# A change to a kernel

A Trainium2 kernel in raw Bass. Each change is traced through the code before it is run; then its result is given, and at the end why.

## The kernel

This version passes the check below. Parts that the changes do not touch are left out, as marked.

~~~python
from contextlib import ExitStack
import numpy as np
import concourse.bass as bass
from concourse import mybir
F32 = mybir.dt.float32
I32 = mybir.dt.int32
U8 = mybir.dt.uint8
ALU = mybir.AluOpType
ACT = mybir.ActivationFunctionType
AX = mybir.AxisListType
D = 128
B = 2
T = 512
N = B * T
NT = N // 128
TB = T // 128
SK = 77
# ... lines 18 to 25 left out
        dict(layer=2, nsub=2, nh=8, scale=8 ** -0.5),
        dict(layer=3, nsub=2, nh=4, scale=128 ** -0.5)]
# ... lines 28 to 36 left out
WIDE0 = 32 * NG
def chunk0(g, c):
# ... lines 39 to 49 stand in the diff
SEL = T // 8
# ... lines 51 to 58 stand in the diff
NS = len(TURNS) * PAIRS
def tiles_done(n):
    r, i = divmod(n, len(TURNS))
    return TB * r + (1, 2, 4)[i]
RING = [("pair", 0), ("turn", 0), ("pair", 1)]
# ... lines 64 to 67 left out
def ring_banks(kind, n):
    at = 2 * (RING.index((kind, n)) % 2)
# ... lines 70 to 93 left out
BANK7 = [("tokens", 1)] + [f for n in sorted(FILL) for f in FILL[n] if f] + [("spread", 7)]
def fill(n, k):
    return FILL.get(n, (None, None, None))[k]
TURNED_BANK = [None, (4, 5, 7, 5, 7)]
# ... lines 98 to 103 stand in the diff
    return dict(wide=1, keys=1, k_placed=1, values=B, v_placed=B)
def copied(a, u, j):
# ... lines 106 to 115 left out
def columns(*widths):
    at, out = 0, {}
# ... lines 118 to 128 left out
COLS = columns(("g", 8), ("lq1", 4), ("lk1", 4), ("lq2", 4), ("lk2", 4), ("subln", 1), ("bp", 1),
# ... lines 130 to 132 left out
def constants():
# ... lines 134 to 178 left out
    place = 512.0 + np.arange(T)[:, None]
# ... lines 180 to 182 left out
def build(nc, A, out):
    with ExitStack() as ctx:
        sems = {}
        def S(name):
            if name not in sems:
                sems[name] = ctx.enter_context(nc.semaphore(name))
            return sems[name]
        def sb(name, shape, dt=F32):
            return ctx.enter_context(nc.sbuf_tensor(name, shape, dt))
        PS = ctx.enter_context(nc.psum_tensor("PS", [128, 8, 512], F32))
# ... lines 193 to 198 left out
        ctxf = ctxr[:].rearrange("p b k -> p (b k)")
        wa = sb("wa", [128, 4, 4, 128])
        wa0, wa1, wa2, wa3 = (wa[:, n] for n in range(4))
        wqk0 = sb("wqk0", [128, 2, 4 * WIDE0])
        wf1 = sb("wf1", [128, 3, 128])
# ... lines 204 to 218 left out
        mask3f = sb("mask3", [128, N])
        mask3 = mask3f[:].bitcast(I32)
        def C(name, p=128):
            lo, hi = CONST[name]
            return cst[0:p, lo:hi]
# ... lines 224 to 226 left out
        def V(name, p=128, j=None):
            lo, hi = COLS[name]
            return cols[0:p, lo:hi] if j is None else cols[0:p, lo + j:lo + j + 1]
        def R(name):
# ... lines 231 to 236 stand in the diff
        h = [hp[:, b, 1:T + 1] for b in range(B)]
        tg = sb("tg", [128, 8])
        small = sb("small", [128, 16])
# ... lines 240 to 263 left out
        OT = sb("OT", [128, B, 2, T])
        G = OT[:].rearrange("p b z t -> p b (z t)")
        qf = OT[:, 0]
        den = sb("den", [128, 4, T])
# ... lines 268 to 270 left out
        att = sb("att", [128, B, T])
        rms = sb("rms", [128, B, 64])
        rmsr = sb("rmsr", [128, B, TB, 16])
        yb = sb("yb", [128, B, T])
# ... lines 275 to 281 left out
        r8t = sb("r8t", [128, 10, 8])
# ... lines 283 to 285 left out
        GC = [[OT[:, b, n, :] for n in range(2)] for b in range(B)]
        destb = sq[:].rearrange("p b t -> p (b t)")
        gateb = xc[:].rearrange("p b t -> p (b t)")
# ... lines 289 to 297 left out
        QK = [wmoe[:, r * 2 * T:(r + 1) * 2 * T].rearrange("p (j t) -> p j t", j=2) for r in range(2)]
# ... lines 299 to 368 left out
        def arrived(eng, *names):
            for n in sorted({lot[name] for name in names}):
                eng.wait_ge(S(f"loaded_{n}"), 16 * len(loads[n]))
# ... lines 372 to 378 left out
        xb = [x[:, b * T:(b + 1) * T] for b in range(B)]
        @block.tensor
        def _(pe):
            def mm(o, l, r, start=True, stop=True):
                return nc.tensor.matmul(o, l, r, start=start, stop=stop, skip_group_check=True)
            def keep_clock(bank, *widths):
                for w in widths:
                    mm(PS[:, bank, 0:w], ident, cst[:, 0:w])
            def ln_centre(i, b):
                if i > 0:
                    pe.wait_ge(S(f"x_ready_{b}"), i)
# ... lines 390 to 395 stand in the diff
            def layernorm(i):
                for part in (ln_centre, ln_variance):
# ... lines 398 to 419 left out
            def attention0():
                def query(u, bank):
                    s = u % 4
                    mm(PS[0:WIDE0, bank, :], wqk0[:, 0, s * WIDE0:(s + 1) * WIDE0], h[u // 4]).then_inc(S("st_query"), 1)
# ... lines 424 to 461 left out
                def turn(b):
                    pe.wait_ge(S("l0_rms_done"), b + 1)
                    for t in range(TB):
                        last = nc.tensor.transpose(PS[:, 7, t * 128:(t + 1) * 128], ot0[:, b, t, 0:128], ident)
# ... lines 466 to 471 stand in the diff
                for b in range(B):
                    ln_variance(0, b)
                arrived(pe, "ctx", "wa0")
                pe.wait_ge(S("l0_widened"), 4)
# ... lines 476 to 481 stand in the diff
                        c0, m = chunk0(0, c)
                        last = mm(PS[0:m, 6, (2 * b + c) * 128:(2 * b + c) * 128 + 128], ctxr[:, b, c0:c0 + m], wa0[:, 2, :])
# ... lines 484 to 487 left out
                pe.wait_ge(S("ln_h_1"), 1)
# ... lines 489 to 505 left out
                for u in range(NU):
# ... lines 507 to 527 left out
                    if u > 0:
                        if u + 1 < NU:
                            pe.wait_ge(S("st_added"), u + 2)
                        else:
                            pe.wait_ge(S("st_y_placed"), 1)
# ... lines 533 to 537 left out
                ln_centre(1, 0)
                keep_clock(2, 512)
# ... lines 540 to 549 stand in the diff
            def scores2(u, tiles):
# ... lines 551 to 564 left out
            def attention(a, i, w):
# ... lines 566 to 603 left out
                def turn(b):
                    pe.wait_ge(s_("o_taken"), nsub * (b + 1))
                    if b == 1:
                        pe.wait_ge(s_("y_placed"), 1)
                    for t in range(TB):
                        last = nc.tensor.transpose(PS[:, 7, t * 128:(t + 1) * 128], OT[:, b, 0, t * 128:(t + 1) * 128],
                                                   ident)
# ... lines 611 to 616 stand in the diff
                    yield lambda: project(b)
# ... lines 618 to 621 left out
                for u in range(len(units)):
# ... lines 623 to 637 left out
                    if units[u][0] == 1 and u + 1 < len(units):
# ... lines 639 to 648 stand in the diff
                    if s == 0:
                        pe.wait_ge(S(f"ln_h_{b}"), 7)
                    mm(PS[:, bank, :], WIDE[2][:, 0, s * 128:(s + 1) * 128], h[b]).then_inc(S("st_query"), 1)
                def scores(u, half):
                    b, s = divmod(u, 2)
                    pe.wait_ge(S("st_q_placed"), FIRST["q_placed"] + u + 1)
                    if u or half:
                        pe.wait_ge(S("st_max"), FIRST["max"] + 2 * u + half)
# ... lines 657 to 678 left out
                def weigh(u):
                    b, s = divmod(u, 2)
                    pe.wait_ge(S("st_exps"), FIRST["exps"] + 2 * u + 2)
                    if u:
                        pe.wait_ge(S("st_taken"), FIRST["taken"] + u)
# ... lines 684 to 686 left out
                def turn_sums(u):
                    pe.wait_ge(S("st_o_placed"), FIRST["o_placed"] + u + 1)
                    for t in range(TB):
                        last = nc.tensor.transpose(PS[:, SUM_BANK, t * 128:(t + 1) * 128], oT3[:, t * 128:(t + 1) * 128], ident)
                    last.then_inc(S("st_turned_sums"), 1)
                def turn(b):
                    pe.wait_ge(S("st_taken"), FIRST["taken"] + 2 * (b + 1))
# ... lines 694 to 714 stand in the diff
                query(3, SUM_BANK)
# ... lines 716 to 747 stand in the diff
                    for t in range(TB):
                        n = b * TB + t
                        nc.tensor.transpose(PS[:, 4 + b, t * 128:(t + 1) * 128], h[b][:, t * 128:(t + 1) * 128], ident)
# ... lines 751 to 756 stand in the diff
                pe.wait_ge(S("moe_prefix"), 1)
                mm(PS[:, 7, 0:64], C("tri"), rt[:, 3, :], stop=False)
                mm(PS[:, 7, 0:64], C("ones"), rt[:, 4, :], start=False).then_inc(S("moe_cum"), 1)
                arrived(pe, "rows", "wa1")
# ... lines 761 to 784 left out
                last.then_inc(S("moe_slots"), 1)
                for t in range(NT):
                    last = nc.tensor.transpose(PS[:, 6 + t // 4, (t % 4) * 128:(t % 4) * 128 + 128],
                                               r8t[:, 6, t:t + 1].to_broadcast([128, 128]), ident)
# ... lines 789 to 794 stand in the diff
                    if e >= 2:
# ... lines 796 to 820 left out
            def between():
                def lin_query(b):
                    pe.wait_ge(S(f"ln_h_{b}"), 3)
                    mm(PS[:, 4 + 2 * b, :], wa1[:, 0, :], h[b]).then_inc(S("between"), 1)
# ... lines 825 to 829 left out
                def lin_project(b):
                    pe.wait_ge(S("lin_att"), b + 1)
                    mm(PS[:, 4 + 2 * b, :], wa1[:, 3, :], att[:, b, :]).then_inc(S("between"), 1)
                def mixed(b, n, bank):
                    pe.wait_ge(S("wmix"), 4)
                    pe.wait_ge(S(f"ln_h_{b}"), 4)
                    mm(PS[:, bank, :], wmix[:, 2 * n, :], h[b], stop=False)
                    mm(PS[:, bank, :], wmix[:, 2 * n + 1, :], hp[:, b, 0:T], start=False).then_inc(S("between"), 1)
# ... lines 838 to 843 stand in the diff
                combine(2, 1)
                ln_variance(2, 0)
                combine(3, 1)
                combine(4, 1)
# ... lines 848 to 875 stand in the diff
                mix_values(1, 4)
                scores2(0, (2, 3))
                ln_centre(4, 1)
                ln_variance(4, 1)
                query2(1, 0, 4)
                query2(1, 1, 5)
            def experts():
# ... lines 883 to 894 left out
                def downs(n):
# ... lines 896 to 899 left out
                        return
# ... lines 901 to 906 stand in the diff
                        pe.wait_ge(S("ex_summed"), n - 7)
# ... lines 908 to 911 left out
                def logits(b):
                    for t in range(TB):
                        n = b * TB + t
# ... lines 915 to 921 stand in the diff
                pe.wait_ge(S("ln_h_1"), 6)
# ... lines 923 to 932 left out
            def final_layer():
                arrived(pe, "const3", "wd")
                def prepare(r):
                    b, p = divmod(r, 4)
                    at = ring_banks("pair", r).start
# ... lines 938 to 943 left out
                def tokens(b):
# ... lines 945 to 957 left out
                def scores(n):
# ... lines 959 to 965 left out
                    at, to = ring_banks("turn", n).start, 0
# ... lines 967 to 972 left out
                def turn(n):
                    pe.wait_ge(S("d_exps"), 2 * tiles_done(n))
                    if n == 0:
                        pe.wait_ge(S("ln_h_1"), 8)
                        pe.wait_ge(S("sp_work"), 2)
                    else:
                        pe.wait_ge(S("d_turned"), n)
                    blocks = sum(t + 1 for t in TURNS[n % 3])
                    for z in range(2):
                        for c in range(blocks):
                            last = nc.tensor.transpose(PS[:, 4 + z, c * 128:(c + 1) * 128],
                                                       PR[n % 3][:, z, c * 128:(c + 1) * 128], ident)
                    last.then_inc(S("d_groups"), 1)
# ... lines 986 to 1093 left out
                def filler(f):
# ... lines 1095 to 1100 left out
                    elif kind == "spread":
                        spread(n)
                    else:
# ... lines 1104 to 1118 stand in the diff
                pe.wait_ge(S("sp_htok"), 1)
                values(0, 6)
# ... lines 1121 to 1124 left out
                pe.wait_ge(S("ln_h_1"), 8)
# ... lines 1126 to 1155 left out
        def _(act):
            A_ = nc.scalar.activation
# ... lines 1158 to 1164 stand in the diff
                A_(xc[:, b, :], xc[:, b, :], ACT.Exp, scale=-0.5).then_inc(S(f"ln_rstd_{b}"), 1)
            def norm(i, b):
                ln_squares(i, b)
                ln_root(i, b)
# ... lines 1169 to 1173 left out
            def bias(name, s):
                at = COLS[name][0] - COLS["bq2"][0] + s
# ... lines 1176 to 1194 left out
            def attention(a, i):
# ... lines 1196 to 1200 left out
                def project(b):
                    act.wait_ge(s_("projected"), b + 1)
                    A_(yb[:, b, :], PS[:, 7, :], ACT.Identity, bias=small[:, 11 + a:12 + a]).then_inc(s_("y_placed"), 1)
# ... lines 1204 to 1212 left out
                for u, (b, s) in enumerate(units):
# ... lines 1214 to 1224 left out
                    if s == nsub - 1:
                        todo += [nothing]
                        todo += [lambda b=b: project(b)]
# ... lines 1228 to 1233 stand in the diff
                def place(u, bank):
                    act.wait_ge(S("st_query"), FIRST["query"] + u + 1)
                    A_(QA[:, u, :], PS[:, bank, :], ACT.Identity, bias=bias("bq3", u % 2)).then_inc(S("st_q_placed"), 1)
                def weights(u):
                    act.wait_ge(S("st_turned_scores"), FIRST["turned_scores"] + u + 1)
                    for g in (0, 2):
                        A_(PX[u % 2][0:SK, g:g + 2, :], PS[0:SK, KEY_BANKS[g]:KEY_BANKS[g] + 2, :], ACT.Exp,
                           scale=ATTN[2]["scale"]).then_inc(S("st_exps"), 1)
# ... lines 1242 to 1260 stand in the diff
                    nc.scalar.copy(QA0[:, u, :], PS[0:WIDE0, bank, :]).then_inc(S("st_q_placed"), 1)
                def weights(u, c):
                    for g in range(NG):
                        m = chunk0(g, c)[1]
                        act.wait_ge(S("st_turned_scores"), 6 * u + 3 * c + g + 1)
                        A_(P0[3 * c + g][0:m, :], PS[0:m, 3 + g, :], ACT.Exp, scale=0.5).then_inc(S("st_exps"), 1)
# ... lines 1267 to 1271 left out
                def project(b):
                    act.wait_ge(S("st_projected"), b + 1)
                    A_(yb[:, b, :], PS[:, 7, :], ACT.Identity, bias=V("bp")).then_inc(S("st_y_placed"), 1)
# ... lines 1275 to 1282 left out
                A_(small[:, 2:4], small[:, 0:2], ACT.Exp).then_inc(S("gates"), 1)
# ... lines 1284 to 1288 left out
                for u in range(4 * B):
# ... lines 1290 to 1295 left out
                    if u == 7:
                        project(0)
# ... lines 1298 to 1306 stand in the diff
                                   PS[:, 4 + b, :].rearrange("p (t f) -> p t f", t=TB)).then_inc(S("moe_htok"), 1)
                act.wait_ge(S("moe_diff"), 1)
                A_(rt[:, 2, :], rt[:, 1, :], ACT.Exp).then_inc(S("moe_exp"), 1)
# ... lines 1310 to 1312 left out
                A_(kf[:], PS[0:SK, 6, 0:256].rearrange("p (b f) -> p b f", b=B), ACT.Relu, scale=8 ** -0.5).then_inc(S("lin_kf"), 1)
# ... lines 1314 to 1317 left out
                act.wait_ge(S("moe_slots"), 1)
                for k in range(2):
                    nc.scalar.copy(destb[:, k * 512:(k + 1) * 512], PS[:, 4 + k, :]).then_inc(S("moe_bcopied"), 1)
                act.wait_ge(S("moe_slots"), 2)
                for k in range(2):
                    nc.scalar.copy(gateb[:, k * 512:(k + 1) * 512], PS[:, 6 + k, :]).then_inc(S("moe_bcopied"), 1)
                for e in range(E):
# ... lines 1325 to 1327 left out
                    A_(hid[:, e % 2, :], PS[:, 4 + e % 2, :], ACT.Gelu_apprx_tanh).then_inc(S("moe_gelu"), 1)
                act.preload_act_table_set(ROOTS)
            def between():
                def lin_shares(b):
                    act.wait_ge(S("between"), product("den", b))
                    link(A_(xc[:, b, :], PS[:, 2 * b + 1, :], ACT.Ln, bias=C("tiny")))
                    A_(xc[:, b, :], xc[:, b, :], ACT.Exp, scale=-1.0).then_inc(S("lin_rec"), 1)
                def lin_project(b):
                    act.wait_ge(S("between"), product("project", b))
                    A_(yb[:, b, :], PS[:, 4 + 2 * b, :], ACT.Identity, bias=V("bo1")).then_inc(S("lin_y"), 1)
                def mix_gate(b, bank):
                    act.wait_ge(S("between"), product("r", b))
# ... lines 1340 to 1359 stand in the diff
                mix_gate(1, 7)
# ... lines 1361 to 1364 left out
                ln_root(4, 1)
                weights2(0, 2)
                weights2(0, 3)
# ... lines 1368 to 1374 stand in the diff
                    act.wait_ge(S("ex_up"), n + 1)
# ... lines 1376 to 1382 left out
            def final_layer():
                def pair(r):
                    if r >= 2:
                        act.wait_ge(S("d_scores"), 2 * TB * (r - 1))
                    at = ring_banks("pair", r).start
# ... lines 1388 to 1394 left out
                def tokens(b):
# ... lines 1396 to 1401 left out
                def exps(n):
# ... lines 1403 to 1409 left out
                    for k, t in enumerate(TURNS[i]):
                        for z in range(2):
                            A_(PR[n % 3][:, z, to:to + (t + 1) * 128],
                               PS[:, ring_banks("turn", n).start + z, to:to + (t + 1) * 128], ACT.Exp,
                               bias=mxd[:, n % 2, k, z:z + 1],
# ... lines 1415 to 1426 left out
                def sparse(b, s):
# ... lines 1428 to 1439 left out
                    elif s == "swapped":
                        act.wait_ge(S("sp_product"), made(b, s))
                        A_(sps[:, 0, :], PS[64:128, 7, 0:8], ACT.Exp, scale=-1.0).then_inc(S("sp_gate"), 1)
                def soft(b):
                    act.wait_ge(S("sp_diff"), b + 1)
                    A_(spp, sdiff, ACT.Exp, scale=HP ** -0.5).then_inc(S("sp_p"), 1)
# ... lines 1446 to 1451 left out
                        sparse(*f)
# ... lines 1453 to 1461 stand in the diff
                values(0, 1, 6)
# ... lines 1463 to 1489 left out
        def _(dve):
            link = Chain(dve, "dve_own")
# ... lines 1492 to 1498 stand in the diff
            def residual(b, gate):
                v.scalar_tensor_tensor(xb[b], yb[:, b, :], tg[:, gate:gate + 1], xb[b], ALU.mult,
                                       ALU.add).then_inc(S(f"x_ready_{b}"), 1)
            def context(a):
# ... lines 1503 to 1505 left out
                if a == 2:
                    dve.wait_ge(S("l3_set"), 2)
# ... lines 1508 to 1514 left out
                for b in range(B):
                    dve.wait_ge(s_("values"), before(a, "values") + b + 1)
                    for z in range(2):
# ... lines 1518 to 1522 left out
                        at = (n % 4) * 128 + z * 64
# ... lines 1524 to 1540 left out
            def attention(a, i, layer):
# ... lines 1542 to 1556 left out
                def place(b):
                    dve.wait_ge(s_("turned"), b + 1)
                    v.tensor_copy(att[:, b, :], PS[:, 7, :]).then_inc(s_("att_done"), 1)
# ... lines 1560 to 1589 left out
            def attention3():
# ... lines 1591 to 1598 left out
                def add_max(u):
                    dve.wait_ge(S("st_max_turned"), FIRST["max_turned"] + u + 1)
                    v.tensor_tensor(QA[:, u, :], QA[:, u, :], PS[:, MAX_BANK, :], ALU.add).then_inc(S("st_added"), 1)
                def take(u):
                    b, z = divmod(u, 2)
                    dve.wait_ge(S("st_turned_sums"), FIRST["turned_sums"] + u + 1)
# ... lines 1605 to 1607 left out
                    v.tensor_tensor(dst.rearrange("p t (g f) -> p t g f", g=4), o[:, :, :, 0:16],
# ... lines 1609 to 1619 stand in the diff
                add_max(0)
                maxima(1, 0)
# ... lines 1622 to 1638 stand in the diff
                    for s in range(4):
                        at = (s % 2) * 154 + b * SK
# ... lines 1641 to 1645 left out
                def values():
                    dve.wait_ge(S("pool_set"), POOL_SET["first"])
                    vm = C("vmask0", CUT).rearrange("p (c f) -> p c f", c=2)
                    for b in range(B):
                        for c in range(2):
                            m = chunk0(0, c)[1]
                            at = (2 * b + c) * 128
# ... lines 1653 to 1699 left out
                def place(b):
                    dve.wait_ge(S("st_turned"), b + 1)
                    v.tensor_scalar(att[:, b, :], PS[:, 7, :], small[:, 5:6], None, ALU.mult).then_inc(S("st_att_done"), 1)
                def add(b):
                    dve.wait_ge(S("st_y_placed"), b + 1)
                    residual(b, 0)
# ... lines 1706 to 1711 stand in the diff
                    dve.wait_ge(S("gates"), 2)
                    link(v.tensor_tensor(small[:, 4:5], small[:, 3:4], small[:, 2:3], ALU.subtract))
                    link(v.tensor_scalar(small[:, 4:5], small[:, 4:5], -LAMBDA_INIT, None, ALU.add))
                    link(v.tensor_scalar(small[:, 5:6], V("subln"), 1.0 - LAMBDA_INIT, None, ALU.mult))
# ... lines 1716 to 1721 stand in the diff
                maxima(0, 0)
# ... lines 1723 to 1757 left out
            def moe():
# ... lines 1759 to 1771 left out
                ins.then_inc(S("moe_prefix"), 1)
# ... lines 1773 to 1778 stand in the diff
                link(v.tensor_tensor(rt[:, 7, :], C("slot0"), rt[:, 3, :], ALU.mult))
                link(v.tensor_reduce(r8t[:, 3, :], v3(rt[:, 7, :]), AX.X, ALU.add))
                link(v.tensor_scalar(r8t[:, 4, :], r8t[:, 2, :], float(CAP), 4096.0, ALU.is_gt, ALU.mult))
# ... lines 1782 to 1784 left out
                for t in range(NT):
# ... lines 1786 to 1789 left out
                    v.tensor_scalar(G[:, t % 2, :], pool_iota[:], r8t[:, 5, t:t + 1], None,
                                    ALU.is_equal).then_inc(S("moe_G"), 1)
                dve.wait_ge(S("moe_gathered"), NT)
                for k in range(2):
# ... lines 1794 to 1813 stand in the diff
                    v.tensor_scalar(qf[:, b, :], qf[:, b, :], 0.0, 1e-6, ALU.max, ALU.add).then_inc(S("lin_qf"), 1)
                def lin_divide(b):
                    dve.wait_ge(S("lin_rec"), b + 1)
                    dve.wait_ge(S("between"), product("num", b))
                    v.tensor_tensor(att[:, b, :], PS[:, 2 * b, :], xc[:, b, :], ALU.mult).then_inc(S("lin_att"), 1)
                def lin_add(b):
                    dve.wait_ge(S("lin_y"), b + 1)
                    residual(b, 1)
                def mix_square(b, bank):
                    dve.wait_ge(S("between"), product("k", b))
                    link(v.tensor_scalar(att[:, b, :], PS[:, bank, :], 0.0, None, ALU.max))
                    v.tensor_tensor(att[:, b, :], att[:, b, :], att[:, b, :], ALU.mult).then_inc(S("mix_k2"), 1)
                def mix_add(b, bank):
                    dve.wait_ge(S("between"), product("v", b))
                    dve.wait_ge(S("mix_gate"), b + 1)
                    link(v.scalar_tensor_tensor(yb[:, b, :], PTB[:, 4 + b, :], 1.0, PS[:, bank, :], ALU.add, ALU.mult))
                    v.scalar_tensor_tensor(xb[b], yb[:, b, :], small[:, 14:15], xb[b], ALU.mult,
                                           ALU.add).then_inc(S(f"x_ready_{b}"), 1)
# ... lines 1832 to 1836 left out
                ln_scale(2, 0)
                place_tokens(6, 1)
                lin_features(0)
# ... lines 1840 to 1855 stand in the diff
                mix_add(1, 4)
                masked2(0, 2)
                ln_scale(4, 1)
                masked2(0, 3)
            def experts():
# ... lines 1861 to 1888 left out
                for n in range(4, 20):
# ... lines 1890 to 1893 left out
                    for t in range(TB):
                        at = (b * TB + t) * 8 + e
# ... lines 1896 to 1905 left out
            def final_layer():
# ... lines 1907 to 1924 left out
                def rope_queries():
                    first = QK[0][:, 0, :]
# ... lines 1927 to 1943 left out
                def norm(r):
                    b, q = divmod(r, 4)
                    dve.wait_ge(S("d_spread"), r + 1)
                    dve.wait_ge(S("d_taken"), r + 1)
                    v.tensor_tensor(AVT[:, b, q, :], AVT[:, b, q, :], PS[:, 7, :], ALU.mult).then_inc(S("d_normed"), 1)
# ... lines 1949 to 1953 left out
                def one_hots(b, *tiles):
                    for t in tiles:
                        at = t * 16 + b * 8
# ... lines 1957 to 2029 left out
                def last_add(b, bank):
                    dve.wait_ge(S("last_y"), b + 1)
                    v.scalar_tensor_tensor(xb[b], PS[:, bank, :], tg[:, 7:8], xb[b], ALU.mult,
                                           ALU.add).then_inc(S(f"x_ready_{b}"), 1)
                def filler(f):
                    if f is None or f[0] == "values":
                        return
                    if f[0] == "spread":
                        norm(f[1])
# ... lines 2039 to 2046 stand in the diff
                        maxima(n + 1)
# ... lines 2048 to 2054 left out
                    if n == 4:
                        v.tensor_scalar(wk, wk, -BIG, None, ALU.is_equal).then_inc(S("sp_selected"), 1)
# ... lines 2057 to 2073 left out
            v.tensor_reduce(small[:, 0:1], small[:, 8:12], AX.X, ALU.add).then_inc(S("lam_dots"), 1)
            dve.wait_ge(S("lam_dots"), 1)
            link(v.tensor_tensor(small[:, 8:12], V("lq2"), V("lk2"), ALU.mult))
            v.tensor_reduce(small[:, 1:2], small[:, 8:12], AX.X, ALU.add).then_inc(S("lam_dots"), 1)
# ... lines 2078 to 2087 left out
        def _(pool):
# ... lines 2089 to 2176 left out
            g.tensor_copy(mask3f[:], mask3).then_inc(S("pool_set"), 1)
            for z in range(2):
                pool.wait_ge(S("pool_set"), POOL_SET["mask3"] + z)
                g.memset(den[64 * z + ROT:64 * z + 64], 0.0).then_inc(S("pool_set"), 1)
            pool.wait_ge(S("pool_set"), POOL_SET["last"])
            pool.wait_ge(S("x_ready_0"), 2)
            g.memset(mxn3, 0.0).then_inc(S("l3_set"), 1)
# ... lines 2184 to 2186 left out
            pool.wait_ge(S("pool_set"), POOL_SET["cleared"])
            for j in range(2):
# ... lines 2189 to 2194 stand in the diff
    A = {}
    A["xT"] = i["x"].reshape(N, D).T
# ... lines 2197 to 2258 left out
~~~

## The check

Each version is built for the chip and then run in the instruction-level simulator with its race detector on. The run must end, and the outputs must be finite and agree with the reference within bounds. A version can fail by a data race, a semaphore race, a deadlock, NaN or inf, wrong values, a read of memory that it has not written, or a refusal by the build. The simulator fills memory that was never written with NaN and refuses most reads of bytes that still belong to an earlier tile.

## Change 1, to the kernel above

~~~diff
--- before.py
+++ after.py
@@ -39,11 +39,13 @@
     return (c * CUT, min(CUT, GK - c * CUT))
 PREFETCHED = (1, 5, 7)
 def spread_bank(i, b):
-    return {(7, 1): 4, (3, 1): 7, (4, 1): 7}.get((i, b), 2 * b + 1)
+    return {(7, 1): 4, (4, 1): 7}.get((i, b), 2 * b + 1)
 def centre_bank(i, b):
     if b and i in PREFETCHED:
         return 5
-    return 6 if (i, b) in ((3, 1), (4, 1)) else 2 * b
+    return {(3, 0): 5, (3, 1): 7, (4, 1): 6}.get((i, b), 2 * b)
+CENTRED_BIAS = {(1, 1): 8, (3, 0): 9, (3, 1): 9, (5, 1): 10}
+CENTRED = dict(first=1, all=5)
 NHD = 8
 HP = 64
 ROT = 32
@@ -51,8 +53,8 @@
 def made(b, s):
     return SPARSE.index((b, s)) + 1
 PAIRS = B * NHD // 2
-BETWEEN = [("query", 0), ("den", 0), ("num", 0), ("project", 0), ("query", 1), ("k", 0), ("den", 1), ("num", 1),
-           ("r", 0), ("v", 0), ("project", 1), ("k", 1), ("r", 1), ("v", 1)]
+BETWEEN = [("query", 0), ("den", 0), ("num", 0), ("project", 0), ("k", 0), ("query", 1), ("r", 0), ("den", 1),
+           ("num", 1), ("v", 0), ("project", 1), ("k", 1), ("r", 1), ("v", 1)]
 def product(name, b):
     return BETWEEN.index((name, b)) + 1
 TURNS = [(3,), (2,), (0, 1)]
@@ -98,6 +100,7 @@
 DVE_CHUNKS = [None, (0,)]
 ROW_BANKS, MAX_BANK, SUM_BANK, KEY_BANKS = (0, 1), 2, 3, (4, 5, 6, 7)
 NU3 = 4
+PROJECT_BANKS = (2, 6)
 FIRST = dict(query=8, q_placed=8, scores=16, max=16, max_turned=8, added=8, turned_scores=48, exps=48, weighed=8,
              o_placed=8, turned_sums=8, taken=8, turned=2, att_done=2, projected=2, y_placed=2)
 def signals(c):
@@ -231,6 +234,7 @@
             lo, hi = ROWS[name]
             return rows[0:1, lo:hi]
         ident = C("ident")
+        WC = [wa0[:, 0, :]] + [ctxf[:, 128 * n:128 * n + 128] for n in range(3)]
         sq = sb("sq", [128, B, T])
         xc = sb("xc", [128, B, T])
         hp = sb("hp", [128, B, T + 1])
@@ -390,6 +394,12 @@
                 elif b == 0:
                     arrived(pe, "xT", "const")
                 mm(PS[:, centre_bank(i, b), :], C("center"), xb[b]).then_inc(S(f"ln_centered_{b}"), 1)
+            def join_x(i, b):
+                if i > 1:
+                    pe.wait_ge(S(f"x_ready_{b}"), i - 1)
+                mm(PS[:, centre_bank(i, b), :], C("center"), xb[b], stop=False)
+            def join_att(i, b):
+                mm(PS[:, centre_bank(i, b), :], WC[i // 2], att[:, b, :], start=False).then_inc(S(f"ln_centered_{b}"), 1)
             def ln_variance(i, b):
                 pe.wait_ge(S(f"ln_sq_{b}"), i + 1)
                 mm(PS[:, spread_bank(i, b), :], C("mean"), sq[:, b, :]).then_inc(S(f"ln_var_{b}"), 1)
@@ -466,6 +476,8 @@
                     last.then_inc(S("st_turned"), 1)
                 def project(b):
                     pe.wait_ge(S("st_att_done"), b + 1)
+                    if b == 1:
+                        join_att(1, 1)
                     mm(PS[:, 7, :], wa0[:, 3, :], att[:, b, :]).then_inc(S("st_projected"), 1)
                 for b in range(B):
                     ln_centre(0, b)
@@ -476,6 +488,7 @@
                 for s in range(4):
                     last = mm(PS[0:WIDE0, 4 + s // 2, (s % 2) * 154:(s % 2) * 154 + 154],
                               wqk0[:, 1, s * WIDE0:(s + 1) * WIDE0], ctxr[:, :, 0:SK])
+                last = mm(PS[:, 4, 400:401], C("center"), V("bp"))
                 last.then_inc(S("l0_keys"), 1)
                 for b in range(B):
                     for c in range(2):
@@ -540,10 +553,9 @@
                 ln_variance(1, 0)
                 keep_clock(2, 512, 512)
                 turn(1)
-                keep_clock(2, 512)
+                pe.wait_ge(S("centred"), CENTRED["first"])
+                join_x(1, 1)
                 project(1)
-                keep_clock(2, 512, 512)
-                pe.wait_ge(S("st_y_placed"), B)
             def query2(b, n, bank):
                 pe.wait_ge(S(f"ln_h_{b}"), 5)
                 mm(PS[:, bank, :], WIDE[1][:, 0, n * 128:(n + 1) * 128], h[b]).then_inc(S("at_query"), 1)
@@ -611,6 +623,8 @@
                     last.then_inc(s_("turned"), 1)
                 def project(b):
                     pe.wait_ge(s_("att_done"), b + 1)
+                    if b == 1:
+                        join_att(i + 1, 1)
                     mm(PS[:, 7, :], w[:, 3, :], att[:, b, :]).then_inc(s_("projected"), 1)
                 def ending(b):
                     yield lambda: turn(b)
@@ -639,10 +653,10 @@
                         step()
                 ln_centre(i + 1, 0)
                 step()
+                join_x(i + 1, 1)
                 ln_variance(i + 1, 0)
                 while todo:
                     step()
-                pe.wait_ge(s_("y_placed"), B)
             def attention3():
                 def query(u, bank):
                     b, s = divmod(u, 2)
@@ -694,21 +708,19 @@
                     if b == 0:
                         pe.wait_ge(S("st_added"), FIRST["added"] + NU3)
                     else:
-                        pe.wait_ge(S("st_y_placed"), FIRST["y_placed"] + 1)
+                        pe.wait_ge(S("x_ready_0"), 7)
                     for t in range(TB):
                         last = nc.tensor.transpose(PS[:, MAX_BANK, t * 128:(t + 1) * 128], OT[:, b, 0, t * 128:(t + 1) * 128],
                                                    ident)
                     last.then_inc(S("st_turned"), 1)
-                def project(b):
-                    pe.wait_ge(S("st_att_done"), FIRST["att_done"] + b + 1)
-                    mm(PS[:, MAX_BANK, :], wa3[:, 3, :], att[:, b, :]).then_inc(S("st_projected"), 1)
                 layernorm(6)
                 pe.wait_ge(S("at_k_placed"), 2)
                 query(0, 4)
-                query(1, 5)
+                query(1, 7)
                 pe.wait_ge(S("l3_set"), 2 + 5)
                 pe.wait_ge(S("pool_set"), POOL_SET["last"])
                 pe.wait_ge(S("l3_set"), 2 + 5 + 1)
+                pe.wait_ge(S("ln_h_1"), 7)
                 scores(0, 0)
                 query(2, 6)
                 scores(0, 1)
@@ -716,32 +728,37 @@
                 turn_max(0)
                 scores(1, 0)
                 for u in range(NU3):
+                    if u == 3:
+                        turn(0)
                     turned_scores(u)
                     if u + 1 < NU3:
                         scores(u + 1, 1)
+                    if u == 3:
+                        pe.wait_ge(S("st_att_done"), FIRST["att_done"] + 1)
+                        join_att(7, 0)
                     if u > 0:
                         turn_sums(u - 1)
                     if u + 1 < NU3:
                         turn_max(u + 1)
                     if u + 2 < NU3:
                         scores(u + 2, 0)
+                    if u == 2:
+                        pe.wait_ge(S("l3_set"), 8 + 2)
+                        join_x(7, 0)
                     if u == 3:
-                        turn(0)
-                        keep_clock(ROW_BANKS[0], 512)
-                        project(0)
+                        project3(0)
                     weigh(u)
-                ln_centre(7, 0)
+                ln_variance(7, 0)
                 turn_sums(NU3 - 1)
-                ln_variance(7, 0)
+                pe.wait_ge(S("l3_set"), 8 + 4)
+                join_x(7, 1)
                 turn(1)
-                keep_clock(KEY_BANKS[0], 512)
-                project(1)
+            def project3(b):
+                mm(PS[:, PROJECT_BANKS[b], :], wa3[:, 3, :], att[:, b, :]).then_inc(S("st_projected"), 1)
             def moe():
                 arrived(pe, "rw0")
                 for b in range(B):
-                    if b == 0:
-                        ln_centre(1, 1)
-                    else:
+                    if b == 1:
                         ln_variance(1, 1)
                         keep_clock(2, 512, 512)
                     pe.wait_ge(S(f"ln_h_{b}"), 2)
@@ -751,6 +768,7 @@
                         last = mm(PS[:, 6, n * 8:n * 8 + 8], h[b][:, t * 128:(t + 1) * 128], rw0[:, 0:8])
                     last.then_inc(S("moe_logits"), 1)
                 pe.wait_ge(S("moe_htok"), 2)
+                pe.wait_ge(S("st_y_placed"), B)
                 context(1, wa2, "bv2")
                 pe.wait_ge(S("at_k_placed"), 1)
                 keep_clock(0, 512)
@@ -789,6 +807,8 @@
                 last.then_inc(S("moe_slots"), 1)
                 arrived(pe, "w1", "w2")
                 pe.wait_ge(S("at_v_placed"), 4)
+                mm(PS[:, 3, 256:257], C("center"), V("bo1"))
+                mm(PS[:, 3, 257:258], C("center"), small[:, 12:13]).then_inc(S("moe_slots"), 1)
                 pe.wait_ge(S("moe_ein"), 2)
                 pe.wait_ge(S("moe_bcopied"), 4)
                 def up(e):
@@ -838,6 +858,7 @@
                 def mix_values(b, bank):
                     pe.wait_ge(S("mix_k2"), b + 1)
                     mm(PS[:, bank, :], wf1[:, 2, :], att[:, b, :]).then_inc(S("between"), 1)
+                pe.wait_ge(S("centred"), CENTRED["all"])
                 combine(0, 1)
                 combine(1, 1)
                 ln_centre(2, 0)
@@ -848,28 +869,33 @@
                 lin_query(0)
                 combine(5, 1)
                 lin_sums(0)
+                join_x(3, 0)
                 combine(6, 1)
                 combine(7, 1)
+                pe.wait_ge(S("lin_att"), 1)
+                join_att(3, 0)
+                ln_centre(2, 1)
+                ln_variance(3, 0)
                 lin_project(0)
-                ln_centre(2, 1)
-                ln_centre(3, 0)
                 ln_variance(2, 1)
-                ln_variance(3, 0)
-                keep_clock(5, 512)
+                arrived(pe, "wf1")
+                pe.wait_ge(S("lin_y"), 1)
+                mixed(0, 1, 4)
                 lin_query(1)
-                arrived(pe, "wf1")
-                mixed(0, 1, 4)
+                mixed(0, 0, 0)
                 lin_sums(1)
-                mixed(0, 0, 0)
                 mix_values(0, 1)
+                join_x(3, 1)
+                pe.wait_ge(S("lin_att"), 2)
+                join_att(3, 1)
                 lin_project(1)
                 ln_centre(4, 0)
-                ln_centre(3, 1)
+                ln_variance(3, 1)
                 ln_variance(4, 0)
-                ln_variance(3, 1)
                 pe.wait_ge(S("at_k_placed"), 1)
                 query2(0, 0, 4)
                 query2(0, 1, 5)
+                pe.wait_ge(S("lin_y"), 2)
                 mixed(1, 1, 6)
                 scores2(0, (0, 1))
                 mixed(1, 0, 7)
@@ -901,6 +927,7 @@
                     pe.wait_ge(S("ex_act"), n + 1)
                     if n == 4:
                         pe.wait_ge(S("ex_prod"), 4)
+                        pe.wait_ge(S("at_y_placed"), B)
                     if n == 6:
                         pe.wait_ge(S("ex_sig"), 1)
                     if n >= 8:
@@ -915,7 +942,6 @@
                         last = mm(PS[:, 6, n * 8:n * 8 + 8], h[b][:, t * 128:(t + 1) * 128], rw0[:, 8:16])
                     return last
                 pe.wait_ge(S("ln_h_0"), 6)
-                ln_centre(5, 1)
                 logits(0)
                 ln_variance(5, 1)
                 ups(0)
@@ -1104,15 +1130,17 @@
                         sparse(*f)
                 pe.wait_ge(S("ln_h_0"), 8)
                 prepare(0)
-                pe.wait_ge(S("st_y_placed"), FIRST["y_placed"] + B)
                 pe.wait_ge(S("pool_set"), POOL_SET["swap"])
+                pe.wait_ge(S("st_att_done"), FIRST["att_done"] + B)
                 for j in (1, 0):
                     mm(PS[:, 2 + j, :], wswap[j], h[0]).then_inc(S("d_swapped"), 1)
+                join_att(7, 1)
+                project3(1)
                 prepare(1)
-                ln_centre(7, 1)
+                ln_variance(7, 1)
                 router(0)
-                ln_variance(7, 1)
                 scores(0)
+                pe.wait_ge(S("x_ready_1"), 7)
                 tokens(0)
                 pe.wait_ge(S("sp_work"), 1)
                 values(1, 7)
@@ -1158,7 +1186,9 @@
             link = Chain(act, "act_own")
             def ln_squares(i, b):
                 act.wait_ge(S(f"ln_centered_{b}"), i + 1)
-                A_(sq[:, b, :], PS[:, centre_bank(i, b), :], ACT.Square).then_inc(S(f"ln_sq_{b}"), 1)
+                at = CENTRED_BIAS.get((i, b))
+                plus = {} if at is None else dict(bias=small[:, at:at + 1])
+                A_(sq[:, b, :], PS[:, centre_bank(i, b), :], ACT.Square, **plus).then_inc(S(f"ln_sq_{b}"), 1)
             def ln_root(i, b):
                 act.wait_ge(S(f"ln_var_{b}"), i + 1)
                 link(A_(xc[:, b, :], PS[:, spread_bank(i, b), :], ACT.Ln, bias=C("eps")))
@@ -1228,6 +1258,7 @@
                     if b == 1 and u + 1 < len(units):
                         step()
                 norm(i + 1, 0)
+                ln_squares(i + 1, 1)
                 while todo:
                     step()
             def attention3():
@@ -1242,19 +1273,15 @@
                 def sums(u):
                     act.wait_ge(S("st_weighed"), FIRST["weighed"] + u + 1)
                     nc.scalar.copy(oT3, PS[:, SUM_BANK, :]).then_inc(S("st_o_placed"), 1)
-                def project(b):
-                    act.wait_ge(S("st_projected"), FIRST["projected"] + b + 1)
-                    A_(yb[:, b, :], PS[:, MAX_BANK, :], ACT.Identity, bias=small[:, 13:14]).then_inc(S("st_y_placed"), 1)
                 layernorm(6)
-                for u, bank in enumerate((4, 5, 6, SUM_BANK)):
+                for u, bank in enumerate((4, 7, 6, SUM_BANK)):
                     place(u, bank)
                 for u in range(NU3):
                     weights(u)
                     if u == 3:
-                        project(0)
+                        ln_squares(7, 0)
                     sums(u)
-                norm(7, 0)
-                project(1)
+                ln_root(7, 0)
             def attention0():
                 def place(u, bank):
                     act.wait_ge(S("st_query"), u + 1)
@@ -1298,9 +1325,10 @@
                 sums(4 * B - 1)
                 norm(1, 0)
                 root(1)
+                ln_squares(1, 1)
                 project(1)
             def moe():
-                norm(1, 1)
+                ln_root(1, 1)
                 for b in range(B):
                     act.wait_ge(S("moe_logits"), b + 1)
                     nc.scalar.copy(htok[:, b * TB:(b + 1) * TB, :],
@@ -1340,20 +1368,20 @@
                     A_(PTB[:, 4 + b, :], PS[:, bank, :], ACT.Tanh, scale=0.5).then_inc(S("mix_gate"), 1)
                 norm(2, 0)
                 lin_shares(0)
+                ln_squares(3, 0)
+                ln_squares(2, 1)
+                ln_root(3, 0)
                 lin_project(0)
-                ln_squares(2, 1)
-                ln_squares(3, 0)
                 ln_root(2, 1)
-                ln_root(3, 0)
-                lin_shares(1)
                 act.preload_act_table_set(TANHS)
                 mix_gate(0, 0)
                 act.preload_act_table_set(ROOTS)
+                lin_shares(1)
+                ln_squares(3, 1)
+                ln_squares(4, 0)
+                ln_root(3, 1)
+                ln_root(4, 0)
                 lin_project(1)
-                ln_squares(4, 0)
-                ln_squares(3, 1)
-                ln_root(4, 0)
-                ln_root(3, 1)
                 place2(0, 0, 4)
                 place2(0, 1, 5)
                 act.preload_act_table_set(TANHS)
@@ -1368,7 +1396,7 @@
                 place2(1, 0, 4)
                 place2(1, 1, 5)
             def experts():
-                norm(5, 1)
+                ln_root(5, 1)
                 act.wait_ge(S("ex_logits"), 1)
                 A_(rt[:, 0, :], PS[:, 6, 0:64], ACT.Sigmoid).then_inc(S("ex_sig"), 1)
                 for n in range(20):
@@ -1453,9 +1481,9 @@
                 pair(0)
                 pair(1)
                 ln_squares(7, 1)
+                ln_root(7, 1)
                 act.wait_ge(S("sp_cleared"), 1)
                 router(0)
-                ln_root(7, 1)
                 tokens(0)
                 values(1, 0, 7)
                 exps(0)
@@ -1492,7 +1520,17 @@
             v = nc.vector
             def ln_scale(i, b):
                 dve.wait_ge(S(f"ln_rstd_{b}"), i + 1)
-                v.tensor_tensor(h[b], PS[:, centre_bank(i, b), :], xc[:, b, :], ALU.mult).then_inc(S(f"ln_h_{b}"), 1)
+                at = CENTRED_BIAS.get((i, b))
+                centred_x = PS[:, centre_bank(i, b), :]
+                if at is None:
+                    last = v.tensor_tensor(h[b], centred_x, xc[:, b, :], ALU.mult)
+                else:
+                    last = v.scalar_tensor_tensor(h[b], centred_x, small[:, at:at + 1], xc[:, b, :], ALU.add, ALU.mult)
+                last.then_inc(S(f"ln_h_{b}"), 1)
+            def centred(n, w, gate):
+                link(v.tensor_reduce(small[:, n:n + 1], w, AX.X, ALU.add))
+                link(v.tensor_scalar(small[:, n:n + 1], small[:, n:n + 1], -1.0 / D, None, ALU.mult))
+                v.tensor_scalar(WC[n], w, small[:, n:n + 1], tg[:, gate:gate + 1], ALU.add, ALU.mult).then_inc(S("centred"), 1)
             def layernorm(i):
                 for b in range(B):
                     ln_scale(i, b)
@@ -1609,11 +1647,13 @@
                                     rec3[:].unsqueeze(3).to_broadcast([128, TB, 4, 16]), ALU.mult).then_inc(S("st_taken"), 1)
                 def place(b):
                     dve.wait_ge(S("st_turned"), FIRST["turned"] + b + 1)
-                    v.tensor_copy(att[:, b, :], PS[:, MAX_BANK, :]).then_inc(S("st_att_done"), 1)
+                    v.tensor_tensor(att[:, b, :], PS[:, MAX_BANK, :], mask3f[:, b * T:(b + 1) * T],
+                                    ALU.mult).then_inc(S("st_att_done"), 1)
                 def add(b):
-                    dve.wait_ge(S("st_y_placed"), FIRST["y_placed"] + b + 1)
-                    link(v.tensor_tensor(yb[:, b, :], yb[:, b, :], mask3f[:, b * T:(b + 1) * T], ALU.mult))
-                    residual(b, 3)
+                    dve.wait_ge(S("st_projected"), FIRST["projected"] + b + 1)
+                    dve.wait_ge(S("l3_set"), 8 + 2 * (b + 1))
+                    v.scalar_tensor_tensor(xb[b], PS[:, PROJECT_BANKS[b], :], tg[:, 3:4], xb[b], ALU.mult,
+                                           ALU.add).then_inc(S(f"x_ready_{b}"), 1)
                 layernorm(6)
                 maxima(0, 0)
                 maxima(0, 1)
@@ -1622,17 +1662,18 @@
                 for u in range(NU3):
                     if u + 1 < NU3:
                         maxima(u + 1, 1)
+                    if u == 3:
+                        place(0)
                     if u > 0:
                         take(u - 1)
                     if u + 1 < NU3:
                         add_max(u + 1)
                     if u + 2 < NU3:
                         maxima(u + 2, 0)
-                place(0)
                 add(0)
                 take(NU3 - 1)
+                ln_scale(7, 0)
                 place(1)
-                ln_scale(7, 0)
                 add(1)
             def attention0():
                 def keys(b):
@@ -1706,6 +1747,9 @@
                 for b in range(B):
                     ln_scale(0, b)
                 dve.wait_ge(S("l0_keys"), 1)
+                dve.wait_ge(S("gates"), 1)
+                dve.wait_ge(S("lam_dots"), 2)
+                v.tensor_scalar(small[:, 8:9], PS[:, 4, 400:401], tg[:, 0:1], None, ALU.mult)
                 for b in range(B):
                     keys(b)
                 def gates():
@@ -1716,6 +1760,7 @@
                     link(v.tensor_scalar(small[:, 6:7], V("mur"), -1.0, 1.0, ALU.mult, ALU.add))
                     link(v.tensor_scalar(small[:, 7:8], V("muk"), -1.0, 1.0, ALU.mult, ALU.add))
                     link(v.tensor_scalar(small[:, 14:15], tg[:, 5:6], 0.5, None, ALU.mult))
+                    centred(0, wa0[:, 3, :], 0)
                 dve.wait_ge(S("l0_values"), 1)
                 values()
                 NU = 4 * B
@@ -1773,6 +1818,7 @@
                 dve.wait_ge(S("moe_exp"), 1)
                 link(v.tensor_reduce(r8t[:, 7, :], v3(rt[:, 2, :]), AX.X, ALU.add))
                 link(v.reciprocal(r8t[:, 6, :], r8t[:, 7, :]))
+                link(v.tensor_scalar(r8t[:, 6, :], r8t[:, 6, :], tg[:, 4:5], None, ALU.mult))
                 dve.wait_ge(S("moe_cum"), 1)
                 link(v.tensor_tensor(rt[:, 6, :], PS[:, 7, 0:64], rt[:, 3, :], ALU.mult))
                 link(v.tensor_reduce(r8t[:, 2, :], v3(rt[:, 6, :]), AX.X, ALU.add))
@@ -1794,20 +1840,28 @@
                     v.tensor_copy(ein[:, k * 512:(k + 1) * 512], PS[:, k, :]).then_inc(S("moe_ein"), 1)
                 context(2)
                 dve.wait_ge(S("moe_bcopied"), 4)
+                arrived(dve, "wa1", "wa2", "wa3")
                 for e in range(E):
                     place_tokens(e, 0)
                     dve.wait_ge(S("moe_down"), e + 1)
                     v.tensor_copy(eo[:, e, :], PS[:, 6 + e % 2, 0:128]).then_inc(S("moe_eo"), 1)
+                    if 1 <= e <= 3:
+                        centred(e, (wa1, wa2, wa3)[e - 1][:, 3, :], e)
+                    elif e == 4:
+                        dve.wait_ge(S("moe_slots"), 3)
+                        v.tensor_scalar(small[:, 9:10], PS[:, 3, 256:257], tg[:, 1:2], None, ALU.mult)
+                        v.tensor_scalar(small[:, 10:11], PS[:, 3, 257:258], tg[:, 2:3], None, ALU.mult)
+                        v.tensor_scalar(small[:, 11:12], small[:, 13:14], tg[:, 3:4], None, ALU.mult).then_inc(S("centred"), 1)
             def place_tokens(e, b):
                 if e >= 2:
                     dve.wait_ge(S("moe_combined"), E * b + e - 1)
-                v.tensor_scalar(GC[b][e % 2], destb[:, b * T:(b + 1) * T], C("slotid")[:, e:e + 1], None,
-                                ALU.is_equal).then_inc(S("moe_GT"), 1)
+                tokens = slice(b * T, (b + 1) * T)
+                v.scalar_tensor_tensor(GC[b][e % 2], destb[:, tokens], C("slotid")[:, e:e + 1], gateb[:, tokens],
+                                       ALU.is_equal, ALU.mult).then_inc(S("moe_GT"), 1)
             def between():
                 def moe_add(b):
                     dve.wait_ge(S("moe_combined"), E * (b + 1))
-                    link(v.tensor_tensor(yb[:, b, :], gateb[:, b * T:(b + 1) * T], PS[:, 2 + b, :], ALU.mult))
-                    residual(b, 4)
+                    v.tensor_tensor(xb[b], xb[b], PS[:, 2 + b, :], ALU.add).then_inc(S(f"x_ready_{b}"), 1)
                 def lin_features(b):
                     dve.wait_ge(S("between"), product("query", b))
                     link(v.tensor_scalar(qf[:, b, :], PS[:, 4 + 2 * b, :], V("bq1"), 8 ** -0.5, ALU.add, ALU.mult))
@@ -1840,16 +1894,16 @@
                 place_tokens(7, 1)
                 lin_divide(0)
                 moe_add(1)
+                ln_scale(3, 0)
                 lin_add(0)
                 ln_scale(2, 1)
-                ln_scale(3, 0)
+                mix_square(0, 4)
                 lin_features(1)
-                mix_square(0, 4)
+                mix_add(0, 1)
                 lin_divide(1)
-                mix_add(0, 1)
+                ln_scale(3, 1)
+                ln_scale(4, 0)
                 lin_add(1)
-                ln_scale(4, 0)
-                ln_scale(3, 1)
                 mix_square(1, 6)
                 masked2(0, 0)
                 masked2(0, 1)
@@ -2039,8 +2093,8 @@
                     else:
                         sparse(*f)
                 rope_queries()
+                ln_scale(7, 1)
                 maxima(0)
-                ln_scale(7, 1)
                 maxima(1)
                 for n in range(1, NS + 1):
                     if n + 1 < NS:
@@ -2189,6 +2243,12 @@
                 g.tensor_copy(wswap[j].rearrange("p (z w) -> p z w", z=2)[:, :, 0:ROT],
                               wd[:, 256 + 64 * j:320 + 64 * j].rearrange("p (z w) -> p z w", z=2)).then_inc(S("pool_set"), 1)
             differences()
+            for b in range(B):
+                pool.wait_ge(S(f"x_ready_{b}"), 6)
+                g.tensor_scalar(yb[:, b, :], mask3f[:, b * T:(b + 1) * T], small[:, 11:12], None,
+                                ALU.mult).then_inc(S("l3_set"), 1)
+                pool.wait_ge(S("l3_set"), 8 + 2 * b + 1)
+                g.tensor_tensor(xb[b], xb[b], yb[:, b, :], ALU.add).then_inc(S("l3_set"), 1)
             final_layer()
 def layout(i):
     f = np.float32
~~~

### Trace

1. Hunks in order.
 - `spread_bank`: (3,1) moves from 7 to 3. `centre_bank`: (3,0)→5, (3,1)→7, (4,1)→6. New `CENTRED_BIAS`, `CENTRED`.
 - `BETWEEN` reordered; `PROJECT_BANKS=(2,6)`; `WC` = wa0[:,0,:] and three 128-column slices of ctxf.
 - PE: `join_x`, `join_att`, used for (1,1), (3,b), (5,1), (7,b). Tiny matmuls go to PS[:,4,400] and PS[:,3,256:258]. `keep_clock` calls and `st_y_placed` waits are removed or moved. attention3 projection becomes `project3`.
 - ACT: biased Square, reordered roots, layer-3 project removed.
 - DVE: biased `ln_scale`, `centred`, mask moved into `place`, gate folded into one-hots and r8t, `moe_add` shortened.
 - Pool: bias times mask added to x before layer 7.

2. Algebra of the join. x_i = x_{i-1} + g*(W^T att + bias). Centering gives C x + C(g W^T att) + g C bias. `centred` forms (w − rowmean)·g, where w is [k, m] as lhsT and `AX.X` sums over m, the output feature. With g a scalar replicated over partitions, matmul(WC, att) = g·C·W^T·att, which is right. The bias column g·C·bp comes from `mm(PS[:, 4, 400:401], C("center"), V("bp"))` and `small[:, 8:9] = PS*tg[:,0:1]`. Correct if tg is replicated, as the old residual already used it.

3. Gates. `centred(0, wa0[:,3,:], 0)` matches residual gate 0; n=1 with gate 1 (lin_add); n=2 with gate 2; n=3 with gate 3. `WC[i // 2]`: i=1→0, 3→1, 5→2, 7→3. Consistent.

4. Scratch: do small columns collide? `centred` n uses small[:, n], n=0..3. Column 0 in gates: small 0:2 were the lambda dots and 2:4 their exps. `gates` waits `gates>=2`, so Exp has read 0:2 before column 0 is overwritten. Columns 8:12 hold lambda products; small[:,8:9] is written after `lam_dots>=2`, whose second increment follows the last reduce. The third and later uses of 9, 10 come after. Column 11 is written as `small[:,13:14]*tg[:,3:4]`, but attention's ACT project uses `bias=small[:, 11 + a:12 + a]`: a=2 gives 13, a=1 gives 12. If a is 1 for layer 2, column 12 is used, in line with `small[:, 12:13]` for (5,1). Column 11 would be a=0, not used since attention0 uses V("bp"). Closed.

5. WC[0] overwrites wa0[:,0,:]. Is it still read? wa0[:,2,:] is the value weight and 3 the projection. wqk0 holds the query/key weights. Who uses wa0[:,0]? Printed lines show none; but wqk0 is presumably built from it, and `l0_widened>=4` precedes the keys. DVE passed `l0_keys>=1`, after PE's wait for `l0_widened` 4. That orders it.

6. WC[1..3] in ctxf, columns 0:384. Reads of ctxr come from PE, among them attention0, `context(1..)` and `context(2)`. DVE's `centred(1..)` runs after `moe_down>=e+1`, e=1. PE's context(1) and context(2) keys and values come before the experts, and the PE waits `at_v_placed 4` before its `moe_slots` third increment. Does a context for a=3 (attention3) read ctxr later? `context(a)` on DVE has `if a == 2: wait l3_set 2`, so context(2) is the layer-3 context, and its values are placed within this phase. `context(2)` on DVE is before the centred calls, and it waits on values. So the ctx reads precede. ctxf size is B*SK or more: 154 would be too small for 384, but ctxr is 3D `p b k` with c0:c0+m up to GK in attention0; an existing wide row of unseen shape. ctxf is already a flattened name. The size is in left-out lines; the build would refuse it if below 384. Context data of 128 features by B by keys: SK=77, GK=3*77=231, so, if a row of ctxr ends at GK, B*231=462 columns. That exceeds 384. Likely closed by that arithmetic.

7. wa1, wa2, wa3 slices [:,3,:] are only read by `centred`; wa3[:,3,:] stays for project3. `arrived(dve,"wa1","wa2","wa3")` guards the loads. DVE `arrived` uses eng.wait_ge, fine.

8. Counter `centred`: (0)→1, e=1,2,3→4, then e=4→5. all=5. The e=4 group's 9 and 10 writes carry no increment, but DVE completions before the third are in queue; readers include ACT `ln_squares(3,0)`. ACT reads small 9 after `ln_centered_0>=4`, set by PE join_att after `centred>=5`. Is the increment of the later DVE instruction covering earlier ones? The passing kernel relies on the same form, e.g. `last.then_inc` on PE. The Trainium skill page on VectorE states that a pipe DRAIN separates consecutive ops, so the later op completes after. For ScalarE and VectorE the queues are strict FIFO. Similarly small[:,8:9] is unincremented, followed by keys(b).

9. Write of PS[:,3,256:258] in moe: bank 3 use around then? PE matmul after `at_v_placed>=4`. DVE reads at e=4 after `moe_slots>=3`. Meanwhile, does PE write bank 3? Combine uses banks 2+b in `between`, and combine(0,1) writes bank 3 after `centred>=ALL`=5. But combine(e,0) in moe writes bank 2. The wait is on the path. Closed. `moe_slots` had counts 1, 2 awaited with ≥, so 3 is new and harmless. Default start=True of the second clears bits, not data, as the PSUM page states. Is bank 3 being read by another engine then? Values placed earlier sit under `at_v_placed`.

10. PS[:,4,400]: bank 4 holds keys at 0..307, column 400 is free. DVE reads after `l0_keys`. Start clears bits only. M=128 rows versus WIDE0=96, fine.

11. Deadlock question in moe: PE waits `at_v_placed>=4` already. DVE at e=4 waits moe_slots 3, earlier on PE. DVE `centred` ordering: PE join_x(1,1) waits `centred>=1`, from gates(), before the unit loop on DVE. Fine.

12. `join_x(1,1)`: i=1, no x wait for i-1=0; centre_bank(1,1)=5. Accumulation open in bank 5 until join_att in project(1); between them only bank-7 work. Bank 5 free: the removed `ln_centre(1,1)` in moe used it after st_y_placed; now at the end of attention0 bank 5 carries P0 scores (3+g), read by ACT exps for unit 7. PE weigh of unit 7 waits the exps. DVE key reads are long past. Closed.
 x_b: DVE adds x after `st_y_placed`; project(1) on PE follows join_x(1,1) in order, so x is read first. WAR is ordered through matmul completion.

13. join_x(3,0): waits x_ready_0≥2; but bank 5. lin_query(0) uses bank 4, lin_sums banks 0,1; free. The join is before lin_add(0), since DVE lin_add waits lin_y after lin_project. lin_features(1) uses bank 6, from lin_query(1).
 x_ready_0 counts: attention0→1, moe→2, lin→3. ln_centre(2,0) waits 2. Good. join_x(3,1): x_ready_1≥2, bank 7. Last use of 7 was lin_sums? `2b+1`=3 for den. Spread (3,1)=3: lin_shares(1) read bank 3 before lin_att? lin_att(1) waits lin_rec 2, so yes. ln_centre(4,0) in bank 0 waits x_ready_0≥4; mix_add(0,1) is earlier on DVE than lin_divide(1). mixed(0,0,0) writes bank 0: r read by mix_gate(0,0), and mix_add waits for mix_gate. Good. `product` order equals PE issue order: query0, den0, num0, project0, k0, query1, r0, den1, num1, v0, project1. Closed.

14. join_x(5,1): x_ready_1≥4, bank 5. ACT's `ln_squares(5,1)` needs PE project(1), hence `y_placed>=1`; ACT has that behind it, because norm(5,0) needs x_0 complete. No cycle.

15. Layer 3, PE. At u=2, turn_max(3) has waited `st_max>=16+8`, so maxima(3,1) has read row bank 0; join_x(7,0) into bank 0 is free. It waits `l3_set>=10`. Pool signals 9 and 10 for b=0, 11 and 12 for b=1; `add(b)` waits 8+2(b+1), which matches.

16. Pool's new x write: who reads xb[b] just before? `pool.wait_ge(S(f"x_ready_{b}"), 6)`, then after its own yb product `g.tensor_tensor(xb[b], xb[b], yb[b], ALU.add)`. x_ready_b = 6 is the experts' result. PE's layernorm(6) runs `ln_centre(6, b)`: `pe.wait_ge(S(f"x_ready_{b}"), i)` with i=6, then `mm(..., C("center"), xb[b])`. Both start from the same value 6. Does another wait order Pool after that matmul? The yb product's wait is Pool's own `l3_set` increment; no `ln_centered_b>=7` or `ln_h_b>=7` stands in the added block. The body of `differences()` is left out; no printed line in it is a stand-in. As printed, PE may read x_0 while Pool rewrites it, and a late read would also carry the layer-3 bias into norm 6. For b=1 the same holds: x_ready_1≥6 against ln_centre(6,1). The architecture page of the Trainium skill says engines run in parallel unless a semaphore lies between them, and calls unsynced access a real hazard.

17. Remaining: `place` with mask3f commutes with the projection over features, and the bias gets its mask from Pool; algebra sound. Final layer: `join_att(7,1)` waits att_done 4, with project3(1) in bank 6.

18. Forecast: the earliest fault is the unordered pair in step 16, PE's read of xb[b] in ln_centre(6,b) against Pool's write, both released by x_ready_b = 6. The race detector should report it; otherwise values would usually survive, since the matmul tends to go first.

Verdict before the run: it fails with a data race (chance of passing: 14 in 100).

### Result

The version failed with a data race.

~~~text
RaceCondition: Single-core race (core 0)
WRITE(x) without proper synchronization with prior op READ(x) which is PE instruction #845, but this WRITE is only synchronized with PE instructions through #840.
Prior Instruction I-1437 :  PE Matmult wait:S[x_ready_0]>=6 out=[dt.float32@PS_set:[[4096, 128], [1, 512]]] in=[dt.float32@x_set:[[1024, 128], [1, 512]], dt.float32@cst_set+128:[[1341, 128], [1, 128]]] start_tensor_calc=True stop_tensor_calc=True tile_size=(128, 128) tile_position=(0, 0)  update:S[ln_centered_0]++1
Current Instruction I-4432 :  PL TensorTensor wait:S[l3_set]>=9 out=[dt.float32@x_set:[[1024, 128], [1, 512]]] in=[dt.float32@x_set:[[1024, 128], [1, 512]], dt.float32@yb_set:[[1024, 128], [1, 512]]] op=AluOpType.add  update:S[l3_set]++1
~~~

## Trying a fix

Step 16 found this fault: PE #845 is its `ln_centre(6, 0)`, and the unordered WRITE(x) is Pool's `g.tensor_tensor` behind `l3_set` 9. Pool must wait for `ln_centered_b` at 7, which the matmul itself increments; placed inside the loop, this also mends b=1.

~~~diff
--- before.py
+++ after.py
@@ -2246,4 +2246,5 @@
             for b in range(B):
                 pool.wait_ge(S(f"x_ready_{b}"), 6)
+                pool.wait_ge(S(f"ln_centered_{b}"), 7)
                 g.tensor_scalar(yb[:, b, :], mask3f[:, b * T:(b + 1) * T], small[:, 11:12], None,
                                 ALU.mult).then_inc(S("l3_set"), 1)
~~~

Each layer raises `ln_centered_b` once, so 7 means that layer 6 has read x. The eighth increment comes from `join_att(7, b)`, behind `join_x(7, b)` and its wait on `l3_set`, so it is ordered after Pool's new wait. Neither `ln_centre(6, b)` needs the new Pool block, so no cycle appears. The remaining risk is a later fault in the final layer that the first one hid, such as bank 6 of `project3(1)` beside left-out router lines. Chance of passing: 77 in 100.

The patched version passed the check.

The run confirms that ordering Pool's update of x behind the layer-6 centre matmul clears the report. It covers the left-out lines only as the simulator ran them, and the patched version was not run on a chip.

The patch cures the fault and keeps the whole change. The wait stands before the yb product, which does not touch x, so it also orders that product behind the matmul; only the `g.tensor_tensor` needs the order. The "must" above is too strict: a wait for `ln_h_b` at 7, which follows the same matmul, would order the write as well. The wait on `x_ready_b` becomes redundant.

## Why change 1 failed

The rule comes from the message: a write must be ordered after an earlier read of the same bytes. Before the change no Pool write to x stood here; DVE's `residual(b, 3)` made the update, behind a projection that PE issued after its layer-6 matmuls.

A chip could be harmed: the architecture page calls unsynced access a real hazard, and a late read would take x with the layer-3 bias already added.

The trace in hindsight. The forecast was right, and step 16 decided it.

Step 8 draws too much from the DRAIN where it says "a pipe DRAIN separates consecutive ops, so the later op completes after": the VectorE page calls the DRAIN a start-to-start gap, "**not** a data-visibility fence". The patched version's pass settles the uncounted writes of columns 8, 9 and 10 for the checker only.

Step 7 is wrong if its "only read by `centred`" means that nothing else reads those slices: PE's `lin_project` reads `wa1[:, 3, :]` and the attention `project` reads `w[:, 3, :]`. `centred` does not write them, so nothing follows for the verdict. Step 12 says that only bank-7 work stands between `join_x(1, 1)` and its `join_att`, but in the new code `turn(1)` comes before `join_x(1, 1)` and PE issues no matmul between the two.

Step 6 took the ctxf width of 462 from a guess about left-out lines, and steps 4, 5 and 9 leaned on unseen lines too. So did step 11 where it puts `gates()` before the unit loop on DVE: the call of `gates()` is not printed. The pass of the patched version leaves no simulator fault there. Step 18's "values would usually survive" is not run.

To carry over. When a change gives another engine an in-place update of a tensor, check that its wait follows the completion of every reader of the old value; waiting for the value that also releases those readers orders nothing between them.
